# Two softmax feature-interaction layers over embeddings, then a three-layer dense top

A Trainium2 kernel in raw Bass, and a series of changes to it. Each change is traced through the code, then its result is given.

Indirect DMAs gather 40 embedding fields for 512 samples, and the tensor engine turns them into `e_field`. A loop of 64 turns then handles eight samples each, as two steps of four: GpSimd, vector and scalar engines build the first layer's softmax-weighted products in `x0`, and the tensor engine transposes them through `pT` into `x0T` and multiplies by `cw0_sb` to give `out0`. The second layer of a step, built in `ex`, runs interleaved with the first layer of the steps after it, and its sums are spilled to `x_scratch`. After the loop the spilled sums are read back in eight blocks and multiplied by `cw1`, and a small network ends in `y_sb`. Named semaphores that count steps order the engines, and `dve_step`, through the class `Steps`, orders the vector engine's own dependent instructions.

## The inputs

The reference program's inputs, by name, type and shape:

~~~text
dense_ctx: float32 [512, 16]
ids: int32 [512, 40]
tbl_0: float32 [125000, 32]
tbl_1: float32 [12500, 32]
tbl_2: float32 [125000, 32]
tbl_3: float32 [12500, 32]
tbl_4: float32 [125000, 32]
tbl_5: float32 [12500, 32]
tbl_6: float32 [12500, 32]
tbl_7: float32 [1250, 32]
tbl_8: float32 [1250, 32]
tbl_9: float32 [1250, 32]
tbl_10: float32 [1250, 32]
tbl_11: float32 [1000, 32]
tbl_12: float32 [12500, 32]
tbl_13: float32 [1000, 32]
tbl_14: float32 [125000, 32]
tbl_15: float32 [1000, 32]
tbl_16: float32 [12500, 32]
tbl_17: float32 [12500, 32]
tbl_18: float32 [125000, 32]
tbl_19: float32 [12500, 32]
tbl_20: float32 [1000, 32]
tbl_21: float32 [1250, 32]
tbl_22: float32 [1250, 32]
tbl_23: float32 [1000, 32]
tbl_24: float32 [1000, 32]
tbl_25: float32 [125000, 32]
tbl_26: float32 [1250, 32]
tbl_27: float32 [1000, 32]
tbl_28: float32 [1000, 32]
tbl_29: float32 [1250, 32]
tbl_30: float32 [12500, 32]
tbl_31: float32 [1000, 32]
tbl_32: float32 [1000, 32]
tbl_33: float32 [1250, 32]
tbl_34: float32 [12500, 32]
tbl_35: float32 [1250, 32]
tbl_36: float32 [1250, 32]
tbl_37: float32 [12500, 32]
tbl_38: float32 [1000, 32]
tbl_39: float32 [12500, 32]
W_top1: float32 [416, 512]
b_top1: float32 [512]
W_top2: float32 [512, 256]
b_top2: float32 [256]
W_top3: float32 [256, 1]
L0_rec_wq0: float32 [1, 40, 32]
L0_rec_wk0: float32 [1, 40, 32]
L0_rec_wv0: float32 [1, 40, 32]
L0_rec_cw0: float32 [1, 1600, 200]
L0_rec_wq1: float32 [1, 200, 32]
L0_rec_wk1: float32 [1, 40, 32]
L0_rec_wv1: float32 [1, 40, 32]
L0_rec_cw1: float32 [1, 8000, 200]
~~~

## The kernel

This version passes the check below.

~~~python
from contextlib import ExitStack
import concourse.bass as bass
from concourse import mybir
ALU = mybir.AluOpType
ACT = mybir.ActivationFunctionType
F32 = mybir.dt.float32
I32 = mybir.dt.int32
AX_X = mybir.AxisListType.X
P = 128
B, F, K, G = 512, 40, 32, 200
NB = P // K
FJ, FQ = P // K, F * K // P
C0 = F * F
NCH = -(-C0 // P)
TAIL = C0 - (NCH - 1) * P
GROUPS = [range(0, 4), range(4, 8), range(8, 11), range(11, NCH)]
PAIRS = B // (2 * NB)
H = G // 2
NDENSE, N1, N2 = 16, 512, 256
BPAD = B + 4 * NB
CHUNKS = B // P
FB = 5
BLOCKS = F // FB
def cin_tower(nc, ids, tables, dense, wa, wq1, wd, cw0, cw1, w1, b1, w2, b2, w3, consts, x_scratch, out):
    with ExitStack() as ctx:
        def sb(name, shape, dt=F32):
            return ctx.enter_context(nc.sbuf_tensor(name, shape, dt))
        def bank(name):
            return ctx.enter_context(nc.psum_tensor(name, [P, 512], F32))
        def sem(name):
            return ctx.enter_context(nc.semaphore(name))
        cst = sb("cst", [P, P + K + NB + NB * P])
        ident = cst[:, 0:P]
        delta = cst[:, P:P + K]
        quad = cst[:, P + K:P + K + NB]
        spread = cst[:, P + K + NB:].rearrange("p (i m) -> p i m", i=NB)
        idx = sb("idx", [P, CHUNKS, F], I32)
        gath = sb("gath", [P, 2, F * K])
        e_field = sb("e_field", [P, BPAD, FQ])
        e_row = sb("e_row", [P, 2, F])
        w_row = sb("w_row", [P, 4, F])
        w_field = sb("w_field", [P, 2, FQ])
        wq1_row = sb("wq1_row", [P, G])
        a0a1c0v0 = sb("a0a1c0v0", [P, 4, 2, F])
        ends = sb("ends", [P, 2, 2, 2])
        hold = sb("hold", [P, 2])
        mlo = sb("mlo", [P, 2, F])
        mhi = sb("mhi", [P, 2, F])
        m0 = sb("m0", [P, 2, F])
        x0 = sb("x0", [P, 2, C0])
        sum0 = sb("sum0", [P, F])
        rec0 = sb("rec0", [P, F])
        x0T = sb("x0T", [P, NCH, P])
        cw0_sb = sb("cw0_sb", [P, NCH, G])
        out0 = sb("out0", [P, G])
        low1 = sb("low1", [P, G])
        cm = sb("cm", [P, 2, 2, G])
        m_field = sb("m_field", [P, 2, G])
        a1 = sb("a1", [P, 8, FQ])
        v1 = sb("v1", [P, 8, FQ])
        ex = sb("ex", [P, 8, FQ * G])
        rec1 = sb("rec1", [P, G])
        rec_field = sb("rec_field", [P, 8, G])
        vsel = sb("vsel", [P, 8 * (FQ * 32 + 4)])
        xsum = sb("xsum", [P, 500])
        z0T = sb("z0T", [H, 2, B + 2 * NB])
        ex_flat = ex[:].rearrange("p b x -> p (b x)")
        xblk = ex_flat[:, 0:2 * CHUNKS * FB * G].rearrange("p (a c x) -> p a c x", a=2, c=CHUNKS)
        cwblk = ex_flat[0:H, 8 * FQ * G - 4 * FB * G:8 * FQ * G].rearrange("p (a u j) -> p a u j", a=2, j=G)
        xT = x0T[0:H, 0:8, :].rearrange("p (a c) b -> p a (c b)", a=2)
        zeros = sb("zeros", [H, H])
        z1T = sb("z1T", [H, 2, B])
        w1_sb = sb("w1_sb", [H, 5, N1])
        w2_sb = sb("w2_sb", [P, N1 // P, N2])
        w3_sb = sb("w3_sb", [P, N2 // P])
        b1_sb = sb("b1_sb", [P, N1 // P])
        b2_sb = sb("b2_sb", [P, N2 // P])
        dense_sb = sb("dense_sb", [P, CHUNKS, NDENSE])
        denseT = sb("denseT", [NDENSE, B])
        h1T = gath[:].rearrange("p a b -> p (a b)")[:, 0:4 * 512].rearrange("p (c b) -> p c b", b=B)
        h2T = x0[:].rearrange("p a b -> p (a b)")[:, 0:2 * 512].rearrange("p (c b) -> p c b", b=B)
        y_sb = sb("y_sb", [1, B])
        pT = [bank("pT0"), bank("pT1")]
        pO = bank("pO")
        pC = [bank("pC0"), bank("pC1")]
        pS = bank("pS")
        pR = bank("pR")
        pX = bank("pX")
        names = """loaded_idx loaded loaded_top gathered_even gathered_odd e_turned e_kept padded zeroed
            erow_made abc_made phi0_made phi0_shifted exp0_made x0_scaled x0_made
            x0_turned x0T_kept out0_made out0_kept z0_made z0_kept cm_made
            cm_spread m_kept phi1_made exp1_made sums_made rec_made rec_spread rec_kept
            x1_by_pool x1_by_dve vsel_lo vsel_hi x_summed xsum_kept spilled
            dve_step xblk_even xblk_odd cwblk_even cwblk_odd xb_turned xT_act xT_dve block_used z1_made z1_kept
            dense_turned dense_kept h1_made h1_kept h2_made h2_kept y_made y_kept y_stored"""
        s = {n: sem(n) for n in names.split()}
        gathered = [s["gathered_even"], s["gathered_odd"]]
        xblk_loaded = [s["xblk_even"], s["xblk_odd"]]
        cwblk_loaded = [s["cwblk_even"], s["cwblk_odd"]]
        vflat = vsel[:]
        vdiag = vflat.rearrange("p (b x) -> p b x", x=FQ * 32 + 4)[:, :, 0:FQ * 32].rearrange(
            "p b (f c) -> p b f c", c=32)[:, :, :, 0:4]
        ex4 = ex[:].rearrange("p b (f g) -> p b f g", g=G)
        n_loads = 6
        block = ctx.enter_context(nc.Block())
        STEPS_HEAD, STEPS_TURN = 5 + 2 * 2 + 2 + 1, 1 + 5 + 2 * 2 + 2 * 2 + 1 + 1
        @block.sync
        def _(sp):
            sp.dma_start(idx[:], ids.rearrange("(c p) f -> p c f", p=P)).then_inc(s["loaded_idx"], 16)
            for dst, src in ((cst[:], consts), (w_row[:], wa), (w_field[:], wd), (wq1_row[:], wq1),
                             (cw0_sb[:, 0:NCH - 1, :], cw0[0:(NCH - 1) * P, :].rearrange("(c p) j -> p c j", p=P)),
                             (cw0_sb[0:TAIL, NCH - 1, :], cw0[(NCH - 1) * P:, :])):
                sp.dma_start(dst, src).then_inc(s["loaded"], 16)
            for dst, src in ((w1_sb[:, 0:4, :], w1[0:4 * H, :].rearrange("(c p) j -> p c j", p=H)),
                             (w1_sb[0:NDENSE, 4, :], w1[4 * H:, :]),
                             (w2_sb[:], w2.rearrange("(c p) j -> p c j", p=P)),
                             (w3_sb[:], w3),
                             (b1_sb[:], b1),
                             (b2_sb[:], b2),
                             (dense_sb[:], dense.rearrange("(c p) j -> p c j", p=P))):
                sp.dma_start(dst, src).then_inc(s["loaded_top"], 16)
            def spill(m):
                sp.wait_ge(s["xsum_kept"], m + 1)
                sp.dma_start(x_scratch[:, bass.ds(m * 8, 8), :, :].rearrange("c b j x -> c (b j) x"),
                             xsum[:]).then_inc(s["spilled"], 16)
            with sp.Fori(0, PAIRS) as m:
                spill(m)
            sp.wait_ge(s["spilled"], 16 * PAIRS)
            def load_block(c, buf):
                sp.dma_start(xblk[:, buf, :, :],
                             x_scratch[bass.ds(c, 1), :, 2 * buf:2 * buf + 2, :].rearrange(
                                 "c (n p) j x -> p (c n) (j x)", p=P)).then_inc(xblk_loaded[buf], 16)
                sp.dma_start(cwblk[:, buf, :, :],
                             cw1[bass.ds(c * 2 + buf, 1), :, :, :].rearrange("c u p j -> p (c u) j")
                             ).then_inc(cwblk_loaded[buf], 16)
            load_block(0, 0)
            load_block(0, 1)
            with sp.Fori(1, BLOCKS // 2) as t:
                for buf in range(2):
                    sp.wait_ge(s["block_used"], t * 2 + buf - 1)
                    load_block(t, buf)
            sp.wait_ge(s["y_kept"], 1)
            sp.dma_start(out.rearrange("b o -> o b"), y_sb[:]).then_inc(s["y_stored"], 16)
            sp.wait_ge(s["y_stored"], 16)
        @block.gpsimd
        def _(pool):
            pool.wait_ge(s["loaded_idx"], 16)
            for c in range(CHUNKS):
                if c >= 2:
                    pool.wait_ge(s["e_turned"], 3 * (c - 1))
                for f in range(F):
                    pool.indirect_dma_start(
                        out=gath[:, c % 2, f * K:(f + 1) * K], out_offset=None, in_=tables[f],
                        in_offset=bass.IndirectOffsetOnAxis(ap=idx[:, c, f:f + 1], axis=0),
                    ).then_inc(gathered[c % 2], 16)
            def weighted(p):
                pool.wait_ge(s["erow_made"], p + 1)
                if not isinstance(p, int) or p > 0:
                    pool.wait_ge(s["x0_made"], p * 2)
                pool.tensor_tensor(a0a1c0v0[:], e_row[:].unsqueeze(1).to_broadcast([P, 4, 2, F]),
                                   w_row[:].unsqueeze(2).to_broadcast([P, 4, 2, F]),
                                   ALU.mult).then_inc(s["abc_made"], 1)
                pool.wait_ge(s["abc_made"], p + 1)
            def phi0(t, par, first=False):
                if not first:
                    pool.wait_ge(s["x0_turned"], (t - 1) * 4)
                pool.tensor_tensor(x0[:, par, :].rearrange("p (f g) -> p f g", g=F),
                                   a0a1c0v0[:, 0, par, :].unsqueeze(2).to_broadcast([P, F, F]),
                                   a0a1c0v0[:, 2, par, :].unsqueeze(1).to_broadcast([P, F, F]),
                                   ALU.mult).then_inc(s["phi0_made"], 1)
            def x0_values(t, par):
                pool.wait_ge(s["x0_scaled"], t + 1)
                v = x0[:, par, :].rearrange("p (f g) -> p f g", g=F)
                pool.tensor_tensor(v, v, a0a1c0v0[:, 3, par, :].unsqueeze(2).to_broadcast([P, F, F]),
                                   ALU.mult).then_inc(s["x0_made"], 1)
            def x1(m, i):
                pool.wait_ge(s["rec_kept"], m * 4 + (i // 2 + 1))
                pool.tensor_tensor(ex4[:, i, :, :], ex4[:, i, :, :],
                                   rec_field[:, i, :].unsqueeze(1).to_broadcast([P, FQ, G]),
                                   ALU.mult).then_inc(s["x1_by_pool"], 1)
            def turn(m, prev=True, main=True):
                if main:
                    weighted(m + 1)
                    phi0(m * 2 + 2, 0)
                if prev:
                    x1(m - 1, 4)
                    x1(m - 1, 5)
                if main:
                    x0_values(m * 2 + 2, 0)
                if prev:
                    x1(m - 1, 6)
                if main:
                    phi0(m * 2 + 3, 1)
                if prev:
                    x1(m - 1, 7)
                if main:
                    x1(m, 0)
                    x1(m, 1)
                    x0_values(m * 2 + 3, 1)
                    x1(m, 2)
            pool.wait_ge(s["loaded"], 16 * n_loads)
            weighted(0)
            phi0(0, 0, first=True)
            phi0(1, 1, first=True)
            x0_values(0, 0)
            x0_values(1, 1)
            turn(0, prev=False)
            with pool.Fori(1, PAIRS) as m:
                turn(m)
            turn(PAIRS, main=False)
        @block.vector
        def _(dve):
            class Steps:
                def __init__(self, base):
                    self.base, self.n = base, 0
                def mark(self, ins):
                    ins.then_inc(s["dve_step"], 1)
                    self.n += 1
                def wait(self):
                    dve.wait_ge(s["dve_step"], self.base + self.n)
                def link(self, ins):
                    self.mark(ins)
                    self.wait()
            def guard0(p, st, keep=True):
                if keep:
                    if not isinstance(p, int) or p > 1:
                        dve.wait_ge(s["cm_made"], p * 2 - 2)
                    st.link(dve.tensor_copy(hold[:], ends[:, :, 1, 1]))
                    dve.wait_ge(s["phi0_shifted"], p * 2)
                dve.wait_ge(s["abc_made"], p + 1)
                a = a0a1c0v0[:, 0:2, :, :]
                st.mark(dve.tensor_reduce(ends[:, 0, :, :], a, AX_X, ALU.max))
                st.link(dve.tensor_reduce(ends[:, 1, :, :], a, AX_X, ALU.min))
                c = a0a1c0v0[:, 2, :, :]
                st.mark(dve.tensor_tensor(mhi[:], c, ends[:, 0, 0, :].unsqueeze(2).to_broadcast([P, 2, F]), ALU.mult))
                st.link(dve.tensor_tensor(mlo[:], c, ends[:, 1, 0, :].unsqueeze(2).to_broadcast([P, 2, F]), ALU.mult))
                st.link(dve.tensor_tensor(m0[:], mhi[:], mlo[:], ALU.max))
            def shift0(t, par):
                dve.wait_ge(s["phi0_made"], t + 1)
                v = x0[:, par, :].rearrange("p (f g) -> p f g", g=F)
                dve.tensor_tensor(v, v, m0[:, par, :].unsqueeze(1).to_broadcast([P, F, F]),
                                  ALU.subtract).then_inc(s["phi0_shifted"], 1)
            def scale0(t, par, st):
                dve.wait_ge(s["exp0_made"], t + 1)
                if not isinstance(t, int) or t > 0:
                    dve.wait_ge(s["x0_scaled"], t)
                v = x0[:, par, :].rearrange("p (f g) -> p f g", g=F)
                st.link(dve.tensor_reduce(sum0[:], v.rearrange("p f g -> p g f"), AX_X, ALU.add))
                st.link(dve.reciprocal(rec0[:], sum0[:]))
                dve.tensor_tensor(v, v, rec0[:].unsqueeze(1).to_broadcast([P, F, F]),
                                  ALU.mult).then_inc(s["x0_scaled"], 1)
            def make_cm(t, par, st):
                hi, lo = (ends[:, 0, 1, 0:1], ends[:, 1, 1, 0:1]) if par == 0 else (hold[:, 0:1], hold[:, 1:2])
                dve.wait_ge(s["out0_kept"], t + 1)
                if not isinstance(t, int) or t > 0:
                    dve.wait_ge(s["cm_made"], t)
                st.link(dve.tensor_tensor(cm[:, par, 0, :], out0[:], wq1_row[:], ALU.mult))
                st.link(dve.tensor_scalar(low1[:], cm[:, par, 0, :], lo, None, ALU.mult))
                dve.scalar_tensor_tensor(out=cm[:, par, 1, :], in0=cm[:, par, 0, :], scalar=hi, in1=low1[:],
                                         op0=ALU.mult, op1=ALU.max).then_inc(s["cm_made"], 1)
            def phi1(m, i, prev):
                dve.wait_ge(s["m_kept"], m * 8 + i + 1)
                if prev:
                    dve.wait_ge(s["x_summed"], (m - 1) * 8 + i + 1)
                for f in range(FQ):
                    ins = dve.scalar_tensor_tensor(out=ex4[:, i, f, :], in0=pC[i % 2][:, 0:G],
                                                   scalar=a1[:, i, f:f + 1], in1=m_field[:, i % 2, :],
                                                   op0=ALU.mult, op1=ALU.subtract)
                ins.then_inc(s["phi1_made"], 1)
            def rec_1(t):
                dve.wait_ge(s["sums_made"], t + 1)
                if not isinstance(t, int) or t > 0:
                    dve.wait_ge(s["rec_spread"], t * 2)
                dve.reciprocal(rec1[:], pS[:, 0:G]).then_inc(s["rec_made"], 1)
            def x1(m, i):
                dve.wait_ge(s["rec_kept"], m * 4 + (i // 2 + 1))
                dve.tensor_tensor(ex4[:, i, :, :], ex4[:, i, :, :],
                                  rec_field[:, i, :].unsqueeze(1).to_broadcast([P, FQ, G]),
                                  ALU.mult).then_inc(s["x1_by_dve"], 1)
            def a_of(p):
                return dve.tensor_tensor(a1[:], e_field[:, bass.ds(p * 8, 8), :],
                                         w_field[:, 0, :].unsqueeze(1).to_broadcast([P, 8, FQ]), ALU.mult)
            def vsel_write(half, prev, m):
                if prev:
                    dve.wait_ge(s["x_summed"], (m - 1) * 8 + 4 * half + 4)
                b = slice(4 * half, 4 * half + 4)
                dve.tensor_tensor(vdiag[:, b, :, :], v1[:, b, :].unsqueeze(3).to_broadcast([P, 4, FQ, 4]),
                                  quad.unsqueeze(1).unsqueeze(1).to_broadcast([P, 4, FQ, 4]),
                                  ALU.mult).then_inc(s["vsel_hi" if half else "vsel_lo"], 1)
            def turn(m, prev=True, main=True):
                st = Steps(m * STEPS_TURN + STEPS_HEAD)
                if main:
                    phi1(m, 0, prev)
                    guard0(m + 1, st)
                    shift0(m * 2 + 2, 0)
                if prev:
                    rec_1(m * 2 - 1)
                if main:
                    phi1(m, 1, prev)
                if prev:
                    x1(m - 1, 3)
                if not main:
                    return
                phi1(m, 2, prev)
                make_cm(m * 2 + 1, 1, st)
                scale0(m * 2 + 2, 0, st)
                phi1(m, 3, prev)
                if prev:
                    dve.wait_ge(s["vsel_hi"], m)
                st.link(dve.tensor_tensor(v1[:], e_field[:, bass.ds(m * 8, 8), :],
                                          w_field[:, 1, :].unsqueeze(1).to_broadcast([P, 8, FQ]), ALU.mult))
                vsel_write(0, prev, m)
                phi1(m, 4, prev)
                shift0(m * 2 + 3, 1)
                rec_1(m * 2)
                phi1(m, 5, prev)
                phi1(m, 6, prev)
                make_cm(m * 2 + 2, 0, st)
                scale0(m * 2 + 3, 1, st)
                phi1(m, 7, prev)
                vsel_write(1, prev, m)
                dve.wait_ge(s["phi1_made"], m * 8 + 8)
                st.link(a_of(m + 1))
                assert st.n == STEPS_TURN
            dve.memset(vsel[:], 0.0).then_inc(s["zeroed"], 1)
            dve.memset(zeros[:], 0.0).then_inc(s["zeroed"], 1)
            dve.memset(e_field[:, B:, :], 0.0).then_inc(s["padded"], 1)
            dve.wait_ge(s["zeroed"], 2)
            dve.wait_ge(s["padded"], 1)
            dve.wait_ge(s["loaded"], 16 * n_loads)
            dve.wait_ge(s["e_kept"], 3 * CHUNKS)
            st = Steps(0)
            guard0(0, st, keep=False)
            shift0(0, 0)
            shift0(1, 1)
            scale0(0, 0, st)
            scale0(1, 1, st)
            make_cm(0, 0, st)
            st.link(a_of(0))
            assert st.n == STEPS_HEAD
            turn(0, prev=False)
            with dve.Fori(1, PAIRS) as m:
                turn(m)
            turn(PAIRS, main=False)
            with dve.Fori(0, BLOCKS) as blk:
                for u in range(1, 2 * FB, 2):
                    dve.wait_ge(s["xb_turned"], blk * (2 * FB) + u + 1)
                    dve.tensor_copy(xT[:, 1, :], pT[1][0:H, :]).then_inc(s["xT_dve"], 1)
        @block.scalar
        def _(act):
            for c in range(CHUNKS):
                for g in range(3):
                    q0, q1 = 4 * g, min(4 * g + 4, FQ)
                    act.wait_ge(s["e_turned"], 3 * c + g + 1)
                    nc.scalar.copy(e_field[:, c * P:(c + 1) * P, q0:q1].rearrange("p b q -> p q b"),
                                   pT[(3 * c + g) % 2][:, 0:(q1 - q0) * P].rearrange("p (q b) -> p q b", b=P)
                                   ).then_inc(s["e_kept"], 1)
            act.wait_ge(s["e_kept"], 3 * CHUNKS)
            act.wait_ge(s["padded"], 1)
            def e_rows(p, first=False):
                if not first:
                    act.wait_ge(s["abc_made"], p)
                src = e_field[:, bass.ds(p * 8, 8), :].rearrange("p (s i) q -> p s i q", i=NB)
                dst = e_row[:].rearrange("p s (q j) -> p s q j", j=FJ)
                for i in range(NB):
                    for j in range(FJ):
                        ins = nc.scalar.copy(dst[K * i:K * i + K, :, :, j], src[K * j:K * j + K, :, i, :])
                ins.then_inc(s["erow_made"], 1)
            def exp0(t, par):
                act.wait_ge(s["phi0_shifted"], t + 1)
                nc.scalar.activation(x0[:, par, :], x0[:, par, :], ACT.Exp).then_inc(s["exp0_made"], 1)
            def keep_x0T(t):
                for g in range(4):
                    act.wait_ge(s["x0_turned"], t * 4 + g + 1)
                    whole = [ch for ch in GROUPS[g] if ch < NCH - 1]
                    ins = nc.scalar.copy(x0T[:, whole[0]:whole[-1] + 1, :],
                                         pT[g % 2][:, 0:len(whole) * P].rearrange("p (c b) -> p c b", b=P))
                    if g == 3:
                        ins = nc.scalar.copy(x0T[0:TAIL, NCH - 1, :], pT[1][0:TAIL, P:2 * P])
                    ins.then_inc(s["x0T_kept"], 1)
            def keep_out0(t, first=False):
                act.wait_ge(s["out0_made"], t + 1)
                if not first:
                    act.wait_ge(s["cm_made"], t)
                nc.scalar.copy(out0[:], pO[:, 0:G]).then_inc(s["out0_kept"], 1)
            def keep_z0(t):
                act.wait_ge(s["z0_made"], t + 1)
                nc.scalar.copy(z0T[:, :, bass.ds(t * 4, 4)],
                               pO[0:H, 256:264].rearrange("p (h b) -> p h b", b=4)).then_inc(s["z0_kept"], 1)
            def keep_m(m, i):
                act.wait_ge(s["cm_spread"], m * 8 + i + 1)
                nc.scalar.copy(m_field[:, i % 2, :], pC[i % 2][:, G:2 * G]).then_inc(s["m_kept"], 1)
            def exp1(m, i):
                act.wait_ge(s["phi1_made"], m * 8 + i + 1)
                nc.scalar.activation(ex[:, i, :], ex[:, i, :], ACT.Exp).then_inc(s["exp1_made"], 1)
            def keep_rec(m, i2):
                act.wait_ge(s["rec_spread"], m * 4 + i2 + 1)
                nc.scalar.copy(rec_field[:, 2 * i2:2 * i2 + 2, :],
                               pR[:, 0:2 * G].rearrange("p (b g) -> p b g", g=G)).then_inc(s["rec_kept"], 1)
            def keep_xsum(m, first=False):
                act.wait_ge(s["x_summed"], m * 8 + 8)
                if not first:
                    act.wait_ge(s["spilled"], m * 16)
                nc.scalar.copy(xsum[:], pX[:, 0:500]).then_inc(s["xsum_kept"], 1)
            def turn(m, prev=True, main=True):
                if main:
                    exp1(m, 0)
                    keep_m(m, 2)
                    keep_x0T(m * 2 + 1)
                    keep_out0(m * 2 + 1)
                if prev:
                    keep_rec(m - 1, 2)
                    keep_rec(m - 1, 3)
                if main:
                    exp1(m, 1)
                    keep_m(m, 3)
                    exp0(m * 2 + 2, 0)
                    keep_z0(m * 2 + 1)
                    exp1(m, 2)
                    keep_m(m, 4)
                    exp1(m, 3)
                    keep_m(m, 5)
                    exp1(m, 4)
                    keep_m(m, 6)
                    keep_x0T(m * 2 + 2)
                    keep_out0(m * 2 + 2)
                    keep_rec(m, 0)
                    keep_rec(m, 1)
                    exp1(m, 5)
                    keep_m(m, 7)
                    exp0(m * 2 + 3, 1)
                    keep_z0(m * 2 + 2)
                    exp1(m, 6)
                    keep_m(m, 8)
                if prev:
                    if isinstance(m, int) and m == 1:
                        keep_xsum(0, first=True)
                    else:
                        keep_xsum(m - 1)
                if main:
                    e_rows(m + 2)
                    exp1(m, 7)
                    keep_m(m, 9)
            e_rows(0, first=True)
            exp0(0, 0)
            exp0(1, 1)
            keep_x0T(0)
            keep_out0(0, first=True)
            keep_z0(0)
            keep_m(0, 0)
            keep_m(0, 1)
            e_rows(1)
            turn(0, prev=False)
            turn(1)
            with act.Fori(2, PAIRS) as m:
                turn(m)
            turn(PAIRS, main=False)
            with act.Fori(0, BLOCKS) as blk:
                for u in range(0, 2 * FB, 2):
                    act.wait_ge(s["xb_turned"], blk * (2 * FB) + u + 1)
                    nc.scalar.copy(xT[:, 0, :], pT[0][0:H, :]).then_inc(s["xT_act"], 1)
            act.wait_ge(s["dense_turned"], 1)
            nc.scalar.copy(denseT[:], pT[0][0:NDENSE, :]).then_inc(s["dense_kept"], 1)
            act.wait_ge(s["z1_made"], 1)
            for h, z in enumerate((pS, pR)):
                nc.scalar.copy(z1T[:, h, :], z[0:H, :]).then_inc(s["z1_kept"], 1)
            for c in range(N1 // P):
                act.wait_ge(s["h1_made"], c + 1)
                nc.scalar.activation(h1T[:, c, :], pC[c % 2][:, :], ACT.Relu,
                                     bias=b1_sb[:, c:c + 1]).then_inc(s["h1_kept"], 1)
            for c in range(N2 // P):
                act.wait_ge(s["h2_made"], c + 1)
                nc.scalar.activation(h2T[:, c, :], pT[c][:, :], ACT.Relu,
                                     bias=b2_sb[:, c:c + 1]).then_inc(s["h2_kept"], 1)
            act.wait_ge(s["y_made"], 1)
            nc.scalar.copy(y_sb[:], pX[0:1, :]).then_inc(s["y_kept"], 1)
        @block.tensor
        def _(pe):
            pe.wait_ge(s["loaded"], 16 * n_loads)
            pe.wait_ge(s["zeroed"], 2)
            for c in range(CHUNKS):
                pe.wait_ge(gathered[c % 2], 16 * F * (c // 2 + 1))
                for g in range(3):
                    n = 3 * c + g
                    if n >= 2:
                        pe.wait_ge(s["e_kept"], n - 1)
                    for q in range(4 * g, min(4 * g + 4, FQ)):
                        ins = pe.transpose(pT[n % 2][:, (q - 4 * g) * P:(q - 4 * g + 1) * P],
                                           gath[:, c % 2, q * P:(q + 1) * P], ident)
                    ins.then_inc(s["e_turned"], 1)
            pe.wait_ge(s["e_kept"], 3 * CHUNKS)
            def out0_of(t, par, first=False):
                pe.wait_ge(s["x0_made"], t + 1)
                for g in range(4):
                    if g >= 2:
                        pe.wait_ge(s["x0T_kept"], t * 4 + g - 1)
                    for at, ch in enumerate(GROUPS[g]):
                        n = min(P, C0 - ch * P)
                        ins = pe.transpose(pT[g % 2][0:n, at * P:(at + 1) * P],
                                           x0[:, par, ch * P:ch * P + n], ident)
                    ins.then_inc(s["x0_turned"], 1)
                if not first:
                    pe.wait_ge(s["z0_kept"], t)
                for g, ch in ((g, ch) for g in range(4) for ch in GROUPS[g]):
                    n = min(P, C0 - ch * P)
                    if ch == GROUPS[g][0]:
                        pe.wait_ge(s["x0T_kept"], t * 4 + g + 1)
                    ins = pe.matmul(pO[:, 0:G], x0T[0:n, ch, :], cw0_sb[0:n, ch, :],
                                    start=(ch == 0), stop=(ch == NCH - 1))
                ins.then_inc(s["out0_made"], 1)
            def z0_of(t):
                pe.wait_ge(s["out0_kept"], t + 1)
                for h in range(2):
                    ins = pe.matmul(pO[0:H, 256 + 4 * h:260 + 4 * h], out0[:, h * H:(h + 1) * H], quad,
                                    start=True, stop=True)
                ins.then_inc(s["z0_made"], 1)
            def spread_cm(m, i, first=False):
                par = (i // 4) % 2
                pe.wait_ge(s["cm_made"], m * 2 + (i // 4 + 1))
                if not first:
                    pe.wait_ge(s["phi1_made"], m * 8 + i - 1)
                pe.matmul(pC[i % 2][:, 0:2 * G], spread[:, i % 4, :],
                          cm[:, par, :, :].rearrange("p a g -> p (a g)"),
                          start=True, stop=True).then_inc(s["cm_spread"], 1)
            def sums_of(m, half):
                t = m * 2 + half
                pe.wait_ge(s["exp1_made"], m * 8 + 4 * half + 4)
                if not isinstance(t, int) or t > 0:
                    pe.wait_ge(s["rec_made"], t)
                for f in range(FQ):
                    for i in range(NB):
                        ins = pe.matmul(pS[K * i:K * i + K, 0:G], delta, ex4[:, 4 * half + i, f, :],
                                        start=(f == 0), stop=(f == FQ - 1), skip_group_check=True)
                ins.then_inc(s["sums_made"], 1)
            def spread_rec(m, i2):
                pe.wait_ge(s["rec_made"], m * 2 + (i2 // 2 + 1))
                if not (isinstance(m, int) and m == 0 and i2 == 0):
                    pe.wait_ge(s["rec_kept"], m * 4 + i2)
                for b in range(2):
                    ins = pe.matmul(pR[:, b * G:(b + 1) * G], spread[:, (2 * i2 + b) % 4, :], rec1[:],
                                    start=True, stop=True)
                ins.then_inc(s["rec_spread"], 1)
            def xsum_of(m, i, first=False):
                if i == 3:
                    pe.wait_ge(s["x1_by_dve"], m + 1)
                else:
                    pe.wait_ge(s["x1_by_pool"], m * 7 + (i + 1 if i < 3 else i))
                pe.wait_ge(s["vsel_lo" if i < 4 else "vsel_hi"], m + 1)
                if i == 0 and not first:
                    pe.wait_ge(s["xsum_kept"], m)
                w = vflat[:, i * FQ * 32:(i + 1) * FQ * 32].rearrange("p (f c) -> p f c", c=32)
                for slot in range(3):
                    for c in range(4):
                        f = 4 * slot + c if slot < 2 else 8 + c // 2
                        g0, n = (0, G) if slot < 2 else (H * (c % 2), H)
                        ins = pe.matmul(pX[32 * c:32 * c + 32, slot * G:slot * G + n], w[:, f, :],
                                        ex4[:, i, f, g0:g0 + n], start=(i == 0 and slot == 0),
                                        stop=(i == 7 and slot == 2), skip_group_check=True)
                ins.then_inc(s["x_summed"], 1)
            def turn(m, prev=True, main=True):
                if prev:
                    sums_of(m - 1, 1)
                    xsum_of(m - 1, 1)
                if main:
                    spread_cm(m, 2)
                    out0_of(m * 2 + 1, 1)
                if prev:
                    spread_rec(m - 1, 2)
                    xsum_of(m - 1, 2)
                    spread_rec(m - 1, 3)
                if main:
                    spread_cm(m, 3)
                    z0_of(m * 2 + 1)
                if prev:
                    xsum_of(m - 1, 3)
                if main:
                    spread_cm(m, 4)
                if prev:
                    xsum_of(m - 1, 4)
                if main:
                    spread_cm(m, 5)
                    sums_of(m, 0)
                if prev:
                    xsum_of(m - 1, 5)
                if main:
                    spread_cm(m, 6)
                    out0_of(m * 2 + 2, 0)
                    spread_rec(m, 0)
                if prev:
                    xsum_of(m - 1, 6)
                if main:
                    spread_rec(m, 1)
                    spread_cm(m, 7)
                    z0_of(m * 2 + 2)
                if prev:
                    xsum_of(m - 1, 7)
                if main:
                    spread_cm(m, 8)
                    xsum_of(m, 0, first=not prev)
                    spread_cm(m, 9)
            out0_of(0, 0, first=True)
            z0_of(0)
            spread_cm(0, 0, first=True)
            spread_cm(0, 1, first=True)
            turn(0, prev=False)
            with pe.Fori(1, PAIRS) as m:
                turn(m)
            turn(PAIRS, main=False)
            pe.wait_ge(s["rec_kept"], 4 * PAIRS)
            pe.wait_ge(s["spilled"], 16 * PAIRS)
            for z in (pS, pR):
                pe.matmul(z[0:H, :], zeros[:], xT[:, 0, :],
                          start=True, stop=False, skip_group_check=True)
            with pe.Fori(0, BLOCKS // 2) as t2:
                for buf in range(2):
                    blk = t2 * 2 + buf
                    pe.wait_ge(xblk_loaded[buf], t2 * 16 + 16)
                    pe.wait_ge(cwblk_loaded[buf], t2 * 16 + 16)
                    for u in range(2 * FB):
                        for c in range(CHUNKS):
                            ins = pe.transpose(pT[u % 2][0:H, c * P:(c + 1) * P],
                                               xblk[:, buf, c, u * H:(u + 1) * H], ident)
                        ins.then_inc(s["xb_turned"], 1)
                        pe.wait_ge(s["xT_dve" if u % 2 else "xT_act"], blk * FB + (u // 2 + 1))
                        for h, z in enumerate((pS, pR)):
                            ins = pe.matmul(z[0:H, :], cwblk[:, buf, u, h * H:(h + 1) * H], xT[:, u % 2, :],
                                            start=False, stop=False, skip_group_check=True)
                        if u == 2 * FB - 1:
                            ins.then_inc(s["block_used"], 1)
            pe.wait_ge(s["loaded_top"], 16 * 7)
            for z in (pS, pR):
                ins = pe.matmul(z[0:H, :], zeros[:], xT[:, 0, :], start=False, stop=True, skip_group_check=True)
            ins.then_inc(s["z1_made"], 1)
            for c in range(CHUNKS):
                ins = pe.transpose(pT[0][0:NDENSE, c * P:(c + 1) * P], dense_sb[:, c, :], ident)
            ins.then_inc(s["dense_turned"], 1)
            pe.wait_ge(s["dense_kept"], 1)
            pe.wait_ge(s["z1_kept"], 2)
            zs = [z0T[:, 0, 0:B], z0T[:, 1, 0:B], z1T[:, 0, :], z1T[:, 1, :], denseT[:]]
            for c in range(N1 // P):
                if c >= 2:
                    pe.wait_ge(s["h1_kept"], c - 1)
                for r, z in enumerate(zs):
                    n = z.shape[0]
                    ins = pe.matmul(pC[c % 2][:, :], w1_sb[0:n, r, c * P:(c + 1) * P], z,
                                    start=(r == 0), stop=(r == 4))
                ins.then_inc(s["h1_made"], 1)
            pe.wait_ge(s["h1_kept"], 4)
            for c in range(N2 // P):
                for r in range(N1 // P):
                    ins = pe.matmul(pT[c][:, :], w2_sb[:, r, c * P:(c + 1) * P], h1T[:, r, :],
                                    start=(r == 0), stop=(r == N1 // P - 1))
                ins.then_inc(s["h2_made"], 1)
            pe.wait_ge(s["h2_kept"], 2)
            for r in range(N2 // P):
                ins = pe.matmul(pX[0:1, :], w3_sb[:, r:r + 1], h2T[:, r, :], start=(r == 0), stop=(r == 1))
            ins.then_inc(s["y_made"], 1)
def kernel(**inputs):
    import numpy as np
    import concourse.bacc as bacc
    from concourse.bass_utils import run_bass_kernel_spmd as run
    nc = bacc.Bacc("TRN2", target_bir_lowering=False, num_devices=1)
    arrays = {}
    def given(name, a):
        a = np.ascontiguousarray(a)
        arrays[name] = a
        return nc.dram_tensor(name, a.shape, mybir.dt.from_np(a.dtype), kind="ExternalInput").ap()
    def rows(w):
        return np.tile(np.asarray(w)[0].T, (NB, 1))
    def fields(w):
        return np.asarray(w)[0].reshape(FQ, FJ, K).transpose(1, 2, 0).reshape(P, FQ)
    r = inputs
    ids = given("ids_dram", r["ids"])
    tables = [given(f"tbl_{f}_dram", r[f"tbl_{f}"]) for f in range(F)]
    dense = given("dense_dram", r["dense_ctx"])
    wa = given("wa_dram", np.stack([rows(r["L0_rec_wk0"]), rows(r["L0_rec_wk1"]), rows(r["L0_rec_wq0"]),
                                    rows(r["L0_rec_wv0"])], axis=1))
    wq1 = given("wq1_dram", rows(r["L0_rec_wq1"]))
    wd = given("wd_dram", np.stack([fields(r["L0_rec_wk1"]), fields(r["L0_rec_wv1"])], axis=1))
    cw0 = given("cw0_dram", np.asarray(r["L0_rec_cw0"])[0])
    slices = np.asarray(r["L0_rec_cw1"])[0].reshape(F, 2, H, G)
    order = [sl for c in range(NB) for j in range(FJ)
             for sl in ((4 * c + j, 0), (4 * c + j, 1), (16 + 4 * c + j, 0), (16 + 4 * c + j, 1),
                        (32 + 4 * (c // 2) + j, c % 2))]
    cw1 = given("cw1_dram", slices[[f for f, _ in order], [h for _, h in order]].reshape(BLOCKS, 2 * FB, H, G))
    def columns(v):
        return np.asarray(v).reshape(-1, P).T
    w1, b1 = given("w1_dram", r["W_top1"]), given("b1_dram", columns(r["b_top1"]))
    w2, b2 = given("w2_dram", r["W_top2"]), given("b2_dram", columns(r["b_top2"]))
    w3 = given("w3_dram", columns(r["W_top3"]))
    p = np.arange(P)
    delta = (p[:, None] % K == np.arange(K)[None]).astype(np.float32)
    quad = (p[:, None] // K == np.arange(NB)[None]).astype(np.float32)
    spread = quad[:, :, None] * np.tile(delta, (1, NB))[:, None, :]
    consts = given("consts_dram", np.concatenate([np.eye(P, dtype=np.float32), delta, quad,
                                                  spread.reshape(P, NB * P)], axis=1))
    x_scratch = nc.dram_tensor("x_scratch", (NB, B, FJ, 5 * H), F32, kind="Internal").ap()
    out = nc.dram_tensor("y_dram", (B, 1), F32, kind="ExternalOutput").ap()
    cin_tower(nc, ids, tables, dense, wa, wq1, wd, cw0, cw1, w1, b1, w2, b2, w3, consts, x_scratch, out)
    res = run(nc, [arrays], core_ids=[0])
    return res.results[0]["y_dram"]
~~~

## The check

Each version is built for the chip and then run in the instruction-level simulator with its race detector on. The run must end, and the outputs must be finite and agree with the reference within bounds. A version can fail by a data race (a PSUM bank conflict among them), a semaphore race, a deadlock, NaN or inf, wrong values, a read of memory that it has not written, or a refusal by the build. The simulator fills memory that was never written with NaN and refuses most reads of bytes that still belong to an earlier tile.

## Change 1, to the kernel above

~~~diff
--- before.py
+++ after.py
@@ -242,8 +242,6 @@
                                   ALU.subtract).then_inc(s["phi0_shifted"], 1)
             def scale0(t, par, st):
                 dve.wait_ge(s["exp0_made"], t + 1)
-                if not isinstance(t, int) or t > 0:
-                    dve.wait_ge(s["x0_scaled"], t)
                 v = x0[:, par, :].rearrange("p (f g) -> p f g", g=F)
                 st.link(dve.tensor_reduce(sum0[:], v.rearrange("p f g -> p g f"), AX_X, ALU.add))
                 st.link(dve.reciprocal(rec0[:], sum0[:]))
~~~

The change removes from `scale0` the wait on `x0_scaled` that preceded the `tensor_reduce` into `sum0`. Two things are to be checked: whether the previous call's multiply has finished reading `rec0` before the next `reciprocal` writes it, the two calls in the prologue included, and whether successive increments of `x0_scaled` stay ordered for the wait in `x0_values`.

`rec0` is read by the closing multiply of `scale0`, the one that increments `x0_scaled`, and is next written by `st.link(dve.reciprocal(rec0[:], sum0[:]))` of the following call. Between them stands the `tensor_reduce` into `sum0`, whose `link` adds one to `dve_step` and waits for that count. The Trainium skill, page "PSUM — Partial Sum Buffer", makes the VectorE queue a strict FIFO and fires an update attached to an engine instruction at its completion. Once the reduce has counted, the older multiply is done, and only then does the reciprocal go out.

In the prologue `scale0(1, 1, st)` directly follows `scale0(0, 0, st)`: multiply 0, reduce 1, wait, reciprocal 1. `sum0` is covered too, because the reciprocal that reads it is linked.

`x0_scaled` gains one per call, for steps 0, 1, then `m * 2 + 2` and `m * 2 + 3`. The multiply of step t follows two linked instructions of its own call, so increment t + 1 lands after increment t. `x0_values` waits for t + 1 and sees its own step.

Verdict: it passes the check.

Result: the version passed the check.

## Change 2, to the kernel above

~~~diff
--- before.py
+++ after.py
@@ -305,8 +305,6 @@
                 make_cm(m * 2 + 1, 1, st)
                 scale0(m * 2 + 2, 0, st)
                 phi1(m, 3, prev)
-                if prev:
-                    dve.wait_ge(s["vsel_hi"], m)
                 st.link(dve.tensor_tensor(v1[:], e_field[:, bass.ds(m * 8, 8), :],
                                           w_field[:, 1, :].unsqueeze(1).to_broadcast([P, 8, FQ]), ALU.mult))
                 vsel_write(0, prev, m)
~~~

The change removes the wait on `vsel_hi` that preceded the multiply into `v1` in the vector engine's `turn`. Two things are to be checked: whether `vsel_write(1, ...)` of the preceding turn has finished reading `v1` before that multiply writes it, and whether increments of `vsel_hi` from successive turns stay ordered for the wait in `xsum_of`.

`vsel_write(1, prev, m)` reads `v1[:, 4:8, :]`, and the next write of `v1` is the multiply in turn m + 1. Behind that read, still in turn m, comes `st.link(a_of(m + 1))`: it increments `dve_step` and waits for the total, `(m + 1) * STEPS_TURN + STEPS_HEAD`. The vector queue is a strict FIFO, so when `a_of` has completed, the older `vsel_write` has finished its read. Turn m + 1 adds further links in `guard0`, `make_cm` and `scale0` before it reaches the multiply. `vsel_write(0, prev, m)`, the other reader of `v1`, is older still.

`vsel_hi` gains one per turn. For m of 1 or more, `vsel_write(1, prev, m)` first waits for `x_summed` at `(m - 1) * 8 + 8`, the count given by `xsum_of(m - 1, 7)`. That call itself waits for `vsel_hi` at m. Increment m + 1 therefore follows increment m, both through the tensor engine and through the linked `a_of(m)`. `xsum_of(m, i)` for i from 4 to 7 waits for m + 1 and reads its own turn's `vsel`.

Verdict: it passes the check.

Result: the version passed the check.

## Change 3, on top of change 2

~~~diff
--- before.py
+++ after.py
@@ -187,11 +187,9 @@
                     x1(m - 1, 5)
                 if main:
                     x0_values(m * 2 + 2, 0)
+                    phi0(m * 2 + 3, 1)
                 if prev:
                     x1(m - 1, 6)
-                if main:
-                    phi0(m * 2 + 3, 1)
-                if prev:
                     x1(m - 1, 7)
                 if main:
                     x1(m, 0)
@@ -305,6 +303,8 @@
                 make_cm(m * 2 + 1, 1, st)
                 scale0(m * 2 + 2, 0, st)
                 phi1(m, 3, prev)
+                if prev:
+                    dve.wait_ge(s["vsel_hi"], m)
                 st.link(dve.tensor_tensor(v1[:], e_field[:, bass.ds(m * 8, 8), :],
                                           w_field[:, 1, :].unsqueeze(1).to_broadcast([P, 8, FQ]), ALU.mult))
                 vsel_write(0, prev, m)
@@ -405,11 +405,11 @@
                     exp1(m, 0)
                     keep_m(m, 2)
                     keep_x0T(m * 2 + 1)
-                    keep_out0(m * 2 + 1)
                 if prev:
                     keep_rec(m - 1, 2)
                     keep_rec(m - 1, 3)
                 if main:
+                    keep_out0(m * 2 + 1)
                     exp1(m, 1)
                     keep_m(m, 3)
                     exp0(m * 2 + 2, 0)
@@ -421,9 +421,9 @@
                     exp1(m, 4)
                     keep_m(m, 6)
                     keep_x0T(m * 2 + 2)
-                    keep_out0(m * 2 + 2)
                     keep_rec(m, 0)
                     keep_rec(m, 1)
+                    keep_out0(m * 2 + 2)
                     exp1(m, 5)
                     keep_m(m, 7)
                     exp0(m * 2 + 3, 1)
@@ -487,7 +487,7 @@
                                            gath[:, c % 2, q * P:(q + 1) * P], ident)
                     ins.then_inc(s["e_turned"], 1)
             pe.wait_ge(s["e_kept"], 3 * CHUNKS)
-            def out0_of(t, par, first=False):
+            def turn_x0(t, par):
                 pe.wait_ge(s["x0_made"], t + 1)
                 for g in range(4):
                     if g >= 2:
@@ -497,6 +497,7 @@
                         ins = pe.transpose(pT[g % 2][0:n, at * P:(at + 1) * P],
                                            x0[:, par, ch * P:ch * P + n], ident)
                     ins.then_inc(s["x0_turned"], 1)
+            def out0_of(t, first=False):
                 if not first:
                     pe.wait_ge(s["z0_kept"], t)
                 for g, ch in ((g, ch) for g in range(4) for ch in GROUPS[g]):
@@ -561,12 +562,13 @@
                     xsum_of(m - 1, 1)
                 if main:
                     spread_cm(m, 2)
-                    out0_of(m * 2 + 1, 1)
+                    turn_x0(m * 2 + 1, 1)
                 if prev:
                     spread_rec(m - 1, 2)
+                    spread_rec(m - 1, 3)
                     xsum_of(m - 1, 2)
-                    spread_rec(m - 1, 3)
-                if main:
+                if main:
+                    out0_of(m * 2 + 1)
                     spread_cm(m, 3)
                     z0_of(m * 2 + 1)
                 if prev:
@@ -582,12 +584,13 @@
                     xsum_of(m - 1, 5)
                 if main:
                     spread_cm(m, 6)
-                    out0_of(m * 2 + 2, 0)
+                    turn_x0(m * 2 + 2, 0)
                     spread_rec(m, 0)
+                    spread_rec(m, 1)
                 if prev:
                     xsum_of(m - 1, 6)
                 if main:
-                    spread_rec(m, 1)
+                    out0_of(m * 2 + 2)
                     spread_cm(m, 7)
                     z0_of(m * 2 + 2)
                 if prev:
@@ -596,7 +599,8 @@
                     spread_cm(m, 8)
                     xsum_of(m, 0, first=not prev)
                     spread_cm(m, 9)
-            out0_of(0, 0, first=True)
+            turn_x0(0, 0)
+            out0_of(0, first=True)
             z0_of(0)
             spread_cm(0, 0, first=True)
             spread_cm(0, 1, first=True)
~~~

The change splits `turn_x0` out of `out0_of`, reorders calls on the tensor, scalar and GpSimd engines, and puts back the wait on `vsel_hi`. Two things are to be checked: whether every wait around `spread_rec`, `keep_rec`, `out0_of` and `keep_out0` is met by work the new orders can reach, and whether `x0T` keeps each step's chunks until the matmuls of `out0_of` have read them.

`spread_rec(m - 1, 3)` waits for `rec_kept` at 4m - 1, given by `keep_rec(m - 1, 2)`. That copy needs `spread_rec(m - 1, 2)` and stands behind `keep_x0T(m * 2 + 1)`, fed by the earlier `turn_x0(m * 2 + 1, 1)`. `xsum_of(m - 1, 2)`, whose `x1` ends GpSimd's turn before, and `out0_of(m * 2 + 1)` come next on the tensor queue, `keep_rec(m - 1, 3)` and `keep_out0(m * 2 + 1)` on the scalar queue. The second half pairs `turn_x0`, two `spread_rec`, `out0_of` with `keep_x0T`, two `keep_rec`, `keep_out0`. Its `rec_made` at 2m + 1 comes from `rec_1(m * 2)`, behind `shift0(m * 2 + 3, 1)`; the `phi0` it needs waits for `x0_turned` at 8m + 8, complete with `turn_x0(m * 2 + 1, 1)`. `xsum_of(m - 1, 6)` needs an `x1` that asks for `rec_kept` at 4m, already kept. `vsel_hi` at m dates from the turn before.

`keep_x0T(t + 1)` writes group g after `x0_turned` reaches 4(t + 1) + g + 1. Those transposes follow all 13 matmuls of `out0_of(t)`, and TensorE completes matmuls in program order. Each group of `out0_of(t)` waits for `x0T_kept` at 4t + g + 1, so it reads its own step.

Verdict: it passes the check.

Result: the version passed the check.

## Change 4, on top of change 3

~~~diff
--- before.py
+++ after.py
@@ -562,13 +562,12 @@
                     xsum_of(m - 1, 1)
                 if main:
                     spread_cm(m, 2)
-                    turn_x0(m * 2 + 1, 1)
+                    out0_of(m * 2 + 1, 1)
                 if prev:
                     spread_rec(m - 1, 2)
+                    xsum_of(m - 1, 2)
                     spread_rec(m - 1, 3)
-                    xsum_of(m - 1, 2)
-                if main:
-                    out0_of(m * 2 + 1)
+                if main:
                     spread_cm(m, 3)
                     z0_of(m * 2 + 1)
                 if prev:
~~~

The change replaces `turn_x0(m * 2 + 1, 1)` with `out0_of(m * 2 + 1, 1)`, drops the later `out0_of(m * 2 + 1)`, and puts `xsum_of(m - 1, 2)` between the two `spread_rec` calls. Two things are to be checked: whether the second argument of `out0_of` keeps its wait on `z0_kept` in force, and whether `x0_turned` reaches the counts for which `keep_x0T` and `phi0` wait.

In the version it starts from, the signature is `out0_of(t, first=False)`. The 1 in `out0_of(m * 2 + 1, 1)` therefore binds to `first`, and `if not first:` skips the wait for `z0_kept`. The first matmul into `pO` still stands behind the wait for `x0T_kept`, so the skipped line matters only once that wait passes.

`x0_turned` rises only in `turn_x0`, four per call. `turn_x0(0, 0)` in the prologue brings it to 4, and `keep_x0T(0)` answers with `x0T_kept` at 4. In turn 0 the tensor engine passes `spread_cm(0, 2)` and enters `out0_of(1, 1)`, whose first chunk waits for `x0T_kept` at 1 * 4 + 0 + 1 = 5. That fifth count belongs to `keep_x0T(1)`, where the scalar engine waits for `x0_turned` at 5.

The next four increments of `x0_turned` come from `turn_x0(2, 0)`, behind `out0_of(1, 1)` on the tensor engine. Each engine holds 4 and waits for 5 from the other. `phi0(3, 1)` on GpSimd, which wants 8, cannot be met either.

Verdict: it deadlocks.

Result: the version deadlocked.

~~~text
DeadlockException: Deadlock detected!
simulate(): machine quiescent with 51 timeline(s) still parked — deadlock:
  core 0 I-1295: parked on SemWait { wait: SyncWait { sync_type: semaphore, id: 116, ant_name: Some("x0_turned"), wait_mode: sem_ge_imm, wait_value: Some(5), wait_reg: None }, receive_overhead_ns: 8 }
  core 0 I-1297: parked on DeviceAcquire { device: Engine { engine: Activation, component: WAIT_STAGE }, role: OTHER, parts: DeviceParts { mask: 65535, mode: 0 } }
  core 0 I-1299: parked on DeviceAcquire { device: Engine { engine: Activation, component: WAIT_STAGE }, role: OTHER, parts: DeviceParts { mask: 65535, mode: 0 } }
  core 0 I-1301: parked on DeviceAcquire { device: Engine { engine: Activation, component: WAIT_STAGE }, role: OTHER, parts: DeviceParts { mask: 65535, mode: 0 } }
[cut]
~~~

## Change 5, to the kernel above

~~~diff
--- before.py
+++ after.py
@@ -187,11 +187,9 @@
                     x1(m - 1, 5)
                 if main:
                     x0_values(m * 2 + 2, 0)
+                    phi0(m * 2 + 3, 1)
                 if prev:
                     x1(m - 1, 6)
-                if main:
-                    phi0(m * 2 + 3, 1)
-                if prev:
                     x1(m - 1, 7)
                 if main:
                     x1(m, 0)
~~~

The change moves `phi0(m * 2 + 3, 1)` ahead of `x1(m - 1, 6)` in the GpSimd engine's `turn`. Two things are to be checked: whether the `x0_turned` count for which `phi0` waits can be reached without the two `x1` calls now behind it, and whether `x1_by_pool` still counts the `x1` results in the order that `xsum_of` assumes.

`phi0(m * 2 + 3, 1)` waits for `x0_turned` at (2m + 2) * 4 = 8m + 8, the count after the four transpose groups of `out0_of(m * 2 + 1, 1)`. Ahead of these the tensor engine has `sums_of(m - 1, 1)`, `xsum_of(m - 1, 1)` and `spread_cm(m, 2)`. They need `exp1_made` at 8m, `x1_by_pool` at 7(m - 1) + 2, and `phi1_made` at 8m + 1; their other counts, `rec_made`, `vsel_lo` and `cm_made`, date from the turn before. The count of `phi1_made` comes from `phi1(m, 0, prev)`, which asks for `x_summed` at 8(m - 1) + 1. The transposes need `x0_made` at 2m + 2 and the copies of `keep_x0T(m * 2 + 1)`. None of these includes `x1(m - 1, 6)` or `x1(m - 1, 7)`, so the wait is reachable.

For one pair, `x1` runs on GpSimd for i = 0, 1, 2 in its own turn and for 4, 5, 6, 7 in the next, seven increments in that order. `phi0` increments `phi0_made`, so the move inserts nothing into the count. `xsum_of` waits for 7m + i + 1 below 3 and 7m + i from 4 on: 7m + 6 and 7m + 7 are still the results for i = 6 and 7.

Verdict: it passes the check.

Result: the version passed the check.
